# A change to a kernel

A Trainium2 kernel in raw Bass. Each change is traced through the code before it is run; then its result is given, and at the end why.

## The inputs

From the reference program:

~~~python
kernel_name = 'mk_seq_preln_d1_jaxref_r4_d938a2'
_drawn_inputs = setup_inputs
def setup_inputs(seed: int=0):
    np.random.seed(seed)
    _w = jnp.asarray
    def _L0_attn_setup():
        import jax, jax.numpy as jnp
        import numpy as np
        H = 1024
        D = H // 4
        key = jax.random.key(seed)
        k1, k2, k3, k4, k5 = jax.random.split(key, 5)
        x = jax.random.normal(k1, (4, 1024, H), dtype=jnp.float32)
        s_in = 1.0 / np.sqrt(H)
        Wqkv = jax.random.normal(k2, (H, 3 * D), dtype=jnp.float32) * s_in
        bqkv = jax.random.normal(k3, (3 * D,), dtype=jnp.float32) * 0.01
        Wo = jax.random.normal(k4, (D, H), dtype=jnp.float32) * (1.0 / np.sqrt(D))
        bo = jax.random.normal(k5, (H,), dtype=jnp.float32) * 0.01
        return {'x': x, 'Wqkv': Wqkv, 'bqkv': bqkv, 'Wo': Wo, 'bo': bo}
    _L0_attn_in = _L0_attn_setup()
    def _L0_ffn_setup():
        import jax, jax.numpy as jnp
        import numpy as np
        HID, INT, LAT, NE, K = (1024, 2048, 512, 8, 2)
        LN_EPS = 1e-05
        def _layernorm(x, gamma, beta):
            mu = jnp.mean(x, axis=-1, keepdims=True)
            var = jnp.var(x, axis=-1, keepdims=True)
            return (x - mu) * jax.lax.rsqrt(var + LN_EPS) * gamma + beta
        key = jax.random.key(seed)
        ks = jax.random.split(key, 8)
        s = lambda d: 1.0 / np.sqrt(d)
        return {'hidden_states': jax.random.normal(ks[0], (4, 512, HID), jnp.float32), 'gate_w': jax.random.normal(ks[1], (HID, NE), jnp.float32) * s(HID), 'up_w': jax.random.normal(ks[2], (HID, INT), jnp.float32) * s(HID), 'down_w': jax.random.normal(ks[3], (INT, HID), jnp.float32) * s(INT), 'fc1_w': jax.random.normal(ks[4], (HID, LAT), jnp.float32) * s(HID), 'fc2_w': jax.random.normal(ks[5], (LAT, HID), jnp.float32) * s(LAT), 'expert_w': jax.random.normal(ks[6], (LAT, LAT), jnp.float32), 'ln_gamma': jnp.ones((HID,), jnp.float32), 'ln_beta': jnp.zeros((HID,), jnp.float32)}
    _L0_ffn_in = _L0_ffn_setup()
    _d = {'L0_attn_x': _L0_attn_in['x'], 'L0_attn_Wqkv': _L0_attn_in['Wqkv'], 'L0_attn_bqkv': _L0_attn_in['bqkv'], 'L0_attn_Wo': _L0_attn_in['Wo'], 'L0_attn_bo': _L0_attn_in['bo'], 'L0_ffn_gate_w': _L0_ffn_in['gate_w'], 'L0_ffn_up_w': _L0_ffn_in['up_w'], 'L0_ffn_down_w': _L0_ffn_in['down_w'], 'L0_ffn_fc1_w': _L0_ffn_in['fc1_w'], 'L0_ffn_fc2_w': _L0_ffn_in['fc2_w'], 'L0_ffn_expert_w': _L0_ffn_in['expert_w'], 'L0_ffn_ln_gamma': _L0_ffn_in['ln_gamma'], 'L0_ffn_ln_beta': _L0_ffn_in['ln_beta']}
    _x0 = _d['L0_attn_x']
    _d['L0_attn_x'] = jax.random.normal(jax.random.fold_in(jax.random.key(seed), 1), (2, 2048, 1024), dtype=_x0.dtype)
    del _x0
    return _d
def setup_inputs(seed=0):
    import zlib
    import numpy as np
    out = dict(_drawn_inputs(seed))
    spreads = {'L0_ffn_ln_gamma': (1.0, 0.2), 'L0_ffn_ln_beta': (0.0, 0.1)}
    factors = {'L0_attn_bqkv': 4.043, 'L0_attn_bo': 5.323}
    for name, (base, spread) in spreads.items():
        noise = np.random.default_rng([zlib.crc32(name.encode()), seed]).standard_normal(out[name].shape)
        drawn = base * np.exp(spread * noise) if base else spread * noise
        out[name] = jnp.asarray(drawn.astype(out[name].dtype))
    for name, factor in factors.items():
        out[name] = (out[name] * factor).astype(out[name].dtype)
    return out
~~~

## The kernel

This version passes the check below. Parts that the changes do not touch are left out, as marked.

~~~python
from contextlib import ExitStack
import concourse.bass as bass
from concourse import mybir
ALU = mybir.AluOpType
ACT = mybir.ActivationFunctionType
AX = mybir.AxisListType
F32 = mybir.dt.float32
F32R = mybir.dt.float32r
I32 = mybir.dt.int32
H = 1024
S = 2048
NB = 2
# ... lines 13 to 16 left out
NBK = 4
PER = 140
UP = (1, 2, 6, 3, 7, 5, 4)
DOWN = [(1, 2, 6, 3, 7, 4, 5)] * 3 + [(1, 2, 6, 7, 4, 5, 3)]
LAST = NBK * PER - 10
ORDER = (1, 0)
class Event:
    def __init__(self, sem, keys, by=1, parts=1):
        self.sem, self.by, self.parts, self.n = sem, by, parts, 0
# ... lines 26 to 31 left out
    def up(self, key):
        assert self.keys[self.n // self.parts] == key, (key, self.keys[self.n // self.parts])
        self.n += 1
        return self.sem, self.by
# ... lines 36 to 38 left out
    def up(self):
        self.n += 1
        return self.sem, 1
# ... lines 42 to 45 left out
        self.eng, self.met = eng, {}
    def wait_ge(self, sem, value):
        if self.met.get(id(sem), 0) < value:
            self.met[id(sem)] = value
            self.eng.wait_ge(sem, value)
# ... lines 51 to 77 left out
def layer(nc, x, wqkv, bqkv, wo, bo, gate, upw, down0, down1, expt, fc2, gamma, beta, quad_c,
          x1d, x2d, qd, kd, vd, e2d, ups, downs, out):
    ctx = ExitStack()
    with ctx:
        def sem(name):
            return ctx.enter_context(nc.semaphore(name))
        def ev(name, keys, by=1, parts=1):
            return Event(sem(name), keys, by, parts)
        def dma(name, keys, parts=1):
            return Event(sem(name), keys, 16, parts)
        def sb(name, shape, kb, dt=F32):
            return nc.alloc_sbuf_tensor_at(name, shape, dt, offset=BASE + int(kb * KB))
# ... lines 90 to 135 left out
        pb = [sb(f"pb{i}", [128, 4, 256], kb) for i, kb in enumerate((128, 132, 136, 140, 188))]
        pt = [[sb(f"pt{b}{p}", [128, 16, 256], 64 + 32 * b + 16 * p, F32R) for p in range(2)] for b in range(2)]
        prob = sb("prob", [128, 2048], 128)
        qs = [sb("q0", [128, 2, 2, 256], 136, F32R), sb("q1", [128, 2, 2, 256], 140, F32R)]
        woh = sb("woh", [128, 2, 1024], 144, F32R)
        wol = sb("wol", [128, 2, 1024], 152, F32R)
        aT = [sb("ath", [128, 2, 256], 160, F32R), sb("atl", [128, 2, 256], 162, F32R)]
# ... lines 143 to 149 stand in the diff
        x2n = {13: [x2c[:, 0:8, 128:256], x2c[:, 8:16, 128:256]]}
        for C in range(16):
            if C != 13:
                x2n[C] = [t[:, :] for t in (x2t if C < 13 else x2e if C == 14 else xt)]
        bob = sb("bob", [128, 1024], 188)
        wos = sb("wos", [128, 2, 1024], 192)
        xq = {(a, u): sb(f"xq{a}{u}", [128, 4, 512], 16 * u + 8 * a) for a in range(2) for u in range(2)}
        def xbuf(name, kb):
            return [sb(name + p, [128, 4, 512], kb + d, F32R) for p, d in (("h", 0), ("l", 8))]
        xopA, xopB, xopC = xbuf("xopA", 112), xbuf("xopB", 192), xbuf("xopC", 164)
        xop_first = {(0, 1): xbuf("xop01", 16), (0, 2): xbuf("xop02", 64)}
        xop_next = {1: xbuf("xop1", 92), 2: xbuf("xop2", 72)}
        hq = {"11": sb("hq11", [128, 10, 512], 92), "12": sb("hq12", [128, 10, 512], 32),
              "21": sb("hq21", [128, 10, 512], 52), "22": sb("hq22", [128, 10, 512], 72)}
# ... lines 164 to 169 stand in the diff
        hlast = [pair(f"hz{i}", spare[10 + i]) for i in range(10)]
        stageF = [sb(f"stf{i}", [128, 512], 208 + 2 * i) for i in range(3)]
        gam = sb("gam", [128, 1024], 132)
        bet = sb("bet", [128, 1024], 160)
        oq = {n: sb(n, [128, 4, 512], kb) for n, kb in (("o11", 136), ("oe", 144), ("o21", 152), ("ox", 172))}
        xia, xib = sb("xia", [128, 16, 256], 112), sb("xib", [128, 16, 256], 136)
        xr = [sb("xr0", [128, 1024], 164), sb("xr1", [128, 1024], 168)]
# ... lines 177 to 188 left out
        PREP = prep_steps()
        PT_DVE = [(0, 1), (0, 3), (1, 0), (1, 2), (15, 0), (15, 2), (31, 0), (31, 2)]
        GS = range(32)
        PAIRS = range(16)
        QUARTERS = range(4)
        TURN = {K: [K + 3] for K in range(LAST - 3)}
        for i, s in enumerate((41, 43, 45, 47, 49, 51, 53, 58, 59, 60)):
# ... lines 196 to 204 stand in the diff
        H_SUMS = {}
        for n in range(NBK):
            fin = n == NBK - 1
            for s in range(70):
                H_SUMS[n, s] = [(name, c) for c in range(10) for name, at in
                                (("S2", 3 + 6 * c // 5), ("S4", 14 + c if fin else 14 + 11 * c // 10),
                                 ("S3", 19 + c if fin else 24 + 13 * c // 10)) if at == s]
# ... lines 212 to 223 left out
        p_s = ev("p_s", [(g, kb) for g in GS for kb in QUARTERS])
        p_pv = ev("p_pv", [(C, d) for C in PAIRS for d in range(2)])
# ... lines 226 to 239 left out
        a_exp = ev("a_exp", [(g, kb) for g in GS for kb in QUARTERS])
        a_pt = ev("a_pt", [(g, u) for g in GS for u in QUARTERS])
        a_at = ev("a_at", [(C, d) for C in PAIRS for d in range(2)])
        a_w = ev("a_w", WSEQ)
        a_x = ev("a_x", XKEYS)
# ... lines 245 to 270 left out
        v_stt = ev("v_stt", [(C, u) for C in PAIRS for u in QUARTERS])
# ... lines 272 to 280 left out
        v_x = ev("v_x", [k for k in XKEYS if k not in X_POOL])
# ... lines 282 to 289 left out
        v_w = ev("v_w", W_DVE)
# ... lines 291 to 309 left out
        g_w = ev("g_w", [K for K in WSEQ if K not in W_DVE])
        g_x = ev("g_x", X_POOL)
# ... lines 312 to 318 left out
        d_cst = dma("d_cst", [0], 2)
        d_xh = dma("d_xh", [0], 4)
        d_xi = [dma(f"d_xi{i}", [c for c in range(8) if c % 2 == i], 4) for i in range(2)]
        d_st = [dma(f"d_st{i}", STG[i::5]) for i in range(5)]
        d_e2 = dma("d_e2", range(4), 2)
        d_pb = [dma(f"d_pb{b}", [k for i in range(b, 40, 5) for k in ([(i, 0), (i, 1)] if i >= 20 else [(i, 1)])])
                for b in range(5)]
        d_ps = [dma(f"d_ps{b}", range(b, 40, 5)) for b in range(5)]
        d_ksp = dma("d_ksp", range(4), 2)
        d_vsp = dma("d_vsp", range(4), 2)
        d_qsp = dma("d_qsp", range(8), 2)
        d_q = [dma(f"d_q{i}", range(i, 16, 2)) for i in range(2)]
        d_bo = dma("d_bo", [0])
        d_wo = dma("d_wo", [0])
        d_sh = [dma(f"d_sh{h}", [g for g in GS if h == 0 or g in (1, 15, 17, 31)], 4) for h in range(2)]
        d_kl = [dma(f"d_kl{kb}", [0], 2) for kb in range(4)]
        d_vl = [dma(f"d_vl{d}", [0], 2) for d in range(2)]
# ... lines 336 to 344 stand in the diff
        d_out = [dma(f"d_out{t}", list(range(NBK - 1)) + [(NBK - 1, hh) for hh in range(2 if t < 4 else 1)])
                 for t in range(8)]
        def stg_lo(k):
            return v_stg[k] if k in v_stg else g_stg[k]
        def slab_lo(c, j):
            return v_slab[c, j] if (c, j) in v_slab else g_slab[c, j]
        def prep_done(i, k=2):
            return v_prep[i, k] if i % 3 == 2 else g_prep[i, k]
        def pt_lo(g, u):
            return v_pt[g, u] if (g, u) in v_pt else g_pt[g, u]
        def w_lo(K):
            return v_w[K] if K in v_w else g_w[K]
# ... lines 357 to 376 left out
        def pe_slot(K):
            n, k = divmod(K, PER)
# ... lines 379 to 382 left out
        def s_freed(g, kb):
            return v_stt[(g - 3) // 2, kb] if g in (15, 31) and kb >= 2 else a_exp[g, kb]
        def tok(g):
            return 2048 * ORDER[g // 16] + 128 * (g % 16)
        def rows(n, u):
            return 2048 * ORDER[n // 2] + 1024 * (n % 2) + 512 * u
        def land(g):
            return pland[g % 2 if g < 31 else 2]
# ... lines 391 to 398 left out
        def x2_of(n, u):
            return (XI[0], xib)[u] if n == 0 else xia
        x_at = {1: (0, 0), 2: (1, 0), 6: (0, 0), 3: (1, 1), 7: (0, 1), 5: (0, 0), 4: (1, 0)}
        x_sums = {"T3": ((0, 1), (1, 1), (0, 1), ALU.subtract), "T2": ((0, 0), (0, 1), (0, 0), ALU.add),
                  "T4": ((1, 0), (0, 0), (1, 0), ALU.subtract), "T1": ((0, 0), (1, 1), (0, 0), ALU.subtract)}
        h_of = {1: "11", 2: "12", 6: "11", 3: "12", 7: "11", 4: "22", 5: "21"}
        h_sums = {"S1": ("21", "21", "22", ALU.add), "S2": ("11", "21", "11", ALU.subtract),
                  "S4": ("12", "12", "11", ALU.subtract), "S3": ("11", "22", "11", ALU.subtract)}
        def xop_of(n, p):
            if p in (1, 2):
# ... lines 409 to 415 stand in the diff
            if hh == 0:
                return oq["o11" if t < 4 else "o21"][:, t % 4, :]
            return oq["oe" if (t < 4) == (n == NBK - 1) else "ox"][:, t % 4, :]
        def up_bank(n, s):
            return ((4, 5, 6, 0, 1, 2, 3) if n else range(7))[s % 7]
        def stg_parts(k):
# ... lines 422 to 444 left out
        def pt_parts(g, u):
            src = land(g)[:, :].rearrange("p (i s b) -> p s i b", i=4, b=32)[:, 4 * u:4 * u + 4]
            hi, lo = (pt[g // 2 % 2][p][:, 4 * u:4 * u + 4, 128 * (g % 2):128 * (g % 2) + 128]
                      .rearrange("p s (i b) -> p s i b", b=32) for p in range(2))
            return hi, lo, src
        def at_parts(d):
# ... lines 451 to 457 stand in the diff
        def hop_parts(n, i):
            hi, lo = hslot(n, i)
            return hi[:, :], lo[:, :], hq[h_of[DOWN[n][i // 10]]][:, i % 10, :]
        block = ctx.enter_context(nc.Block())
        @block.sync
        def _(eng):
# ... lines 464 to 477 left out
            def prep_load(i):
# ... lines 479 to 484 left out
                if c < 10:
                    eng.dma_start(pb[b][:, :, :], upw[c][:, :, cols]).then_inc(*d_pb[b].up((i, 1)))
# ... lines 487 to 510 left out
            def qload(C):
                qc = 8 * ORDER[C // 8] + C % 8
                w.wait_ge(*d_qsp[qc // 2])
                eng.dma_start(qs[C % 2][:, :, :, :].rearrange("p l d c -> p (l d c)").bitcast(F32),
                              qd[qc].rearrange("p l d c -> p (l d c)")).then_inc(*d_q[C % 2].up(C))
            def shuffle(g):
                for h in (g - 1, g - 2):
# ... lines 518 to 523 stand in the diff
                    w.wait_ge(*stg_lo(("w", 2, 0)))
                n = 16 // halves(g)
                for h in range(halves(g)):
                    w.wait_ge(*v_tp[g, 4 * (h + 1) // halves(g) - 1])
                    for i in range(4):
                        eng.dma_start(land(g)[:, 512 * i + 32 * n * h:512 * i + 32 * n * (h + 1)],
                                      pturn[32 * i:32 * i + 32, :].rearrange("p (k s) -> p k s", k=4)
                                      [:, :, 32 * n * h:32 * n * (h + 1)]).then_inc(*d_sh[h].up(g))
            def xload(C):
                for i in range(2):
# ... lines 534 to 538 left out
                    else:
                        w.wait_ge(*v_stt[C - 1, 2 * i + 1])
                    eng.dma_start(xt[i][:, :], xf[tok(g):tok(g) + 128, :]).then_inc(*d_x[i].up(g))
            def store1(C):
                for i in range(2):
                    g = 2 * C + i
                    w.wait_ge(*v_stt[C, 2 * i + 1])
                    eng.dma_start(x1d[tok(g):tok(g) + 128, :], x1t[i][:, :]).then_inc(*d_x1[i].up(g))
            def store2(C, i):
                g = 2 * C + i
                w.wait_ge(*g_x2[g])
                eng.dma_start(cut(C, x2d[tok(g):tok(g) + 128, :]), x2n[C][i]).then_inc(*d_x2[i].up(g))
            def load_k(kb):
                w.wait_ge(*p_s[15, kb])
# ... lines 553 to 555 left out
            def load_v(d):
                w.wait_ge(*p_pv[7, d])
# ... lines 558 to 609 left out
            def fetch(i):
                if i >= len(WSEQ):
                    return
                K = WSEQ[i]
                n, k = divmod(K, PER)
                p, c = (UP if k < 70 else DOWN[n])[k % 70 // 10], k % 10
                if k < 70 and p in (1, 2, 4):
                    src = upw[c][:, {1: 0, 2: 1, 4: 3}[p], :]
                elif k < 70:
                    src = ups[c][:, {7: 0, 3: 1, 5: 2, 6: 3}[p], :]
                elif p == 1:
                    src = down0[c][:, 0, :]
                elif p in (2, 3):
                    src = (down1[c] if c < 6 else e2d[c - 6])[:, p - 2, :]
# ... lines 624 to 630 stand in the diff
                for k in range(part, part + parts):
                    g = 8 * n + 4 * u + k
                    w.wait_ge(*d_x2[g % 2][g])
                load_cut(x2_of(n, u), d_in[u], (n, part + parts - 1), x2d[rows(n, u):rows(n, u) + 512, :],
                         4 * part, 4 * (part + parts))
            w.wait_ge(*p_s[1, 3])
# ... lines 637 to 642 stand in the diff
                            store2(pc - 1, k)
                if g == 15:
                    load_k(0)
                if g == 18:
                    shuffle(17)
                    for t in range(2):
                        store2(6, t)
                    load_v(1)
                if i == 0:
                    if g in (16, 32):
                        xload(pc)
                    if pc >= 1 and pc - 1 != 6:
                        store1(pc - 1)
                    if g not in (16, 32):
                        xload(pc)
                    if g < 32 and g != 16:
                        shuffle(g)
# ... lines 660 to 668 stand in the diff
                        w.wait_ge(*p_s[15, 3])
                        qload(9)
                        store1(6)
                    if g == 32:
                        fetch(3)
                else:
                    if g < 32 and g != 17:
                        shuffle(g)
                    if g == 15:
                        for kb in range(1, 4):
                            load_k(kb)
                        for t in range(2):
                            store2(5, t)
                    if g < 28 and g != 15:
# ... lines 683 to 690 stand in the diff
                        fetch(4)
                        fetch(5)
            def load_x1(n, t, buf):
                r = rows(n, 0) + 128 * t
                eng.dma_start(buf[:, :], x1d[r:r + 128, :]).then_inc(*d_xr[t].up(n))
            def store_out(n, t, buf):
                r = rows(n, 0) + 128 * t
                eng.dma_start(of[r:r + 128, :], buf[:, :]).then_inc(*d_out[t].up((n, 0) if n == NBK - 1 else n))
            def turnover(K):
                for k in TURN.get(K, ()):
                    fetch(WAT[k] + 3)
            for n in range(NBK):
                fin = n == NBK - 1
                for s in range(70):
                    turnover(PER * n + s)
                    if n == 0:
                        if s in (0, 2, 4, 6):
                            for u in range(4):
                                w.wait_ge(*v_stt[15, u])
                            w.wait_ge(*pt_lo(31, 2))
                            w.wait_ge(*pt_lo(31, 3))
                            load_x2(0, 1, s // 2)
# ... lines 713 to 729 left out
                for s in range(70):
                    if not (fin and s >= 63):
                        turnover(PER * n + 70 + s)
                    if not fin:
                        if s < 4:
                            w.wait_ge(*p_up[n, 69])
                            load_x2(n + 1, 0, s)
                        if 39 <= s < 43:
                            w.wait_ge(*v_t2[n + 1, 0, 7])
                            load_x2(n + 1, 1, s - 39)
                        if s in (40, 45):
# ... lines 741 to 743 left out
                            else:
                                w.wait_ge(*p_up[0, 59])
                                for i in range(2):
                                    w.wait_ge(*d_x1[i][30 + i])
                                    w.wait_ge(*d_x2[i][30 + i])
# ... lines 749 to 764 left out
            def store_half(t, hh, done):
                r, cols = rows(n, 0) + 128 * t, slice(512 * hh, 512 * hh + 512)
# ... lines 767 to 780 left out
        def _(eng):
            w = Waits(eng)
            def stage_hi(k):
                hi, _, src = stg_parts(k)
                w.wait_ge(*d_st[STG.index(k) % 5][k])
                eng.copy(hi, src).then_inc(*a_stg.up(k))
# ... lines 787 to 795 left out
            def slab_hi(c, j):
                hi, _, src = slab_parts(j)
# ... lines 798 to 800 left out
                eng.copy(hi, src).then_inc(*a_slab.up((c, j)))
            def exps(g):
# ... lines 803 to 808 left out
                for kb in range(4):
                    eng.activation(prob[:, 512 * kb:512 * kb + 512], ps[:, kb, :], ACT.Exp, bias=nm[:, 0:1],
                                   scale=1.0 / 16, accum_out=rs[:, kb:kb + 1]).then_inc(*a_exp.up((g, kb)))
            def pt_hi(g):
                for u in range(4):
                    hi, _, src = pt_parts(g, u)
                    w.wait_ge(*d_sh[u // 2 if halves(g) == 2 else 0][g])
                    if g >= 4:
                        w.wait_ge(*p_pv[g // 2 - 2, 1])
                    w.wait_ge(*p_v[7, 3, 7])
                    if g == 31:
                        w.wait_ge(*d_x2[0][26])
                        w.wait_ge(*d_x2[1][27])
                    eng.copy(hi, src).then_inc(*a_pt.up((g, u)))
            def at_hi(C, d):
                hi, _, src = at_parts(d)
                w.wait_ge(*p_pv[C, d])
                if C:
                    w.wait_ge(*p_wo[C - 1, 3])
                w.wait_ge(*d_qsp[7])
# ... lines 829 to 836 stand in the diff
                    w.wait_ge(*pe_slot(K - 3))
                elif K < LAST + 7:
                    w.wait_ge(*p_up[NBK - 1, 69])
                else:
                    w.wait_ge(*hop_at(NBK - 1, 5, 9))
                eng.copy(hi, src).then_inc(*a_w.up(K))
            def x_hi(n, p, j):
                hi, _, src = x_parts(n, p, j)
                w.wait_ge(*x_from(n, p, j))
                eng.copy(hi, src).then_inc(*a_x.up((n, p, j)))
            def hop_hi(n, i):
                hi, _, src = hop_parts(n, i)
# ... lines 849 to 862 left out
                eng.copy(hi, src).then_inc(*a_hop.up((n, i)))
            def turnover(K):
                for k in TURN.get(K, ()):
                    w_hi(k)
# ... lines 867 to 889 left out
            for c in range(8):
# ... lines 891 to 905 left out
                for ct in (2, 3, 0, 1):
                    hi, _, src = qk_parts(c, ct)
# ... lines 908 to 914 left out
                    eng.activation(hi, src, ACT.Identity, bias=bias[:, ct:ct + 1], scale=1.0).then_inc(*a_qk.up((c, ct)))
                for t in range(4):
# ... lines 917 to 919 left out
                    hi, _, src = v_parts(c, t)
                    w.wait_ge(*p_v[c, t, 7])
                    if c >= 4:
                        w.wait_ge(*d_vsp[c - 4])
                    if c == 0:
                        w.wait_ge(*d_e2[3])
# ... lines 926 to 931 stand in the diff
                if g == 17:
                    at_hi(pc, 1)
                if g == 2:
                    pt_hi(1)
                    exps(2)
                    w.wait_ge(*d_wo[0])
# ... lines 938 to 946 left out
                        pt_hi(g - 1)
                    if g % 2 == 0:
                        exps(g)
                if g in (16, 32):
                    pt_hi(g - 1)
                if g % 2 == 0:
# ... lines 953 to 974 stand in the diff
                    turnover(PER * n + s)
                    squared(n, s)
                    if s < 10:
                        w.wait_ge(*p_up[n, s])
                        eng.copy(hq["12"][:, s, :], ps[:, up_bank(n, s), :]).then_inc(*a_e.up((n, s)))
# ... lines 980 to 985 stand in the diff
                    elif 10 <= s < 14:
                        w.wait_ge(*v_t2[n, 1, 7])
                        x_hi(n, 6, s - 10)
                    if s in (19, 21, 23, 25):
                        if n:
                            w.wait_ge(*p_dn[n - 1, 69, 3])
                        else:
                            for i in range(2):
                                w.wait_ge(*d_x2[i][30 + i])
                                w.wait_ge(*d_x1[i][30 + i])
                                w.wait_ge(*g_x2[30 + i])
                        x_hi(n, 3, (s - 19) // 2)
                    if 31 <= s < 35:
                        w.wait_ge(*p_up[n, 29])
                        x_hi(n, 7, s - 31)
                    if 40 <= s < 44:
                        w.wait_ge(*p_up[n, 39])
                        x_hi(n, 5, s - 40)
                    if 50 <= s < 54:
                        w.wait_ge(*p_up[n, 49])
                        x_hi(n, 4, s - 50)
                    if s >= 67:
                        hop_hi(n, s - 67)
                for s in range(70):
# ... lines 1010 to 1022 left out
                    if not fin:
                        if s in (51, 53, 55, 57):
                            for c in (8, 9):
                                w.wait_ge(*hop_at(n, 7, c))
                            x_hi(n + 1, 1, (s - 51) // 2)
                        if s in (60, 62, 64, 66):
# ... lines 1029 to 1032 left out
                            x_hi(n + 1, 2, (s - 60) // 2)
# ... lines 1034 to 1068 left out
        def _(eng):
# ... lines 1070 to 1073 left out
            def low(parts, ready, done):
                hi, lo, src = parts
                w.wait_ge(*ready)
                eng.tensor_tensor(lo, src, hi.bitcast(F32), ALU.subtract).then_inc(*done)
# ... lines 1078 to 1139 left out
            def slab_low(c, j):
                low(slab_parts(j), a_slab[c, j], v_slab.up((c, j)))
# ... lines 1142 to 1164 left out
            def row_max(g, kb):
                w.wait_ge(*p_s[g, kb])
# ... lines 1167 to 1169 left out
            def neg_max(g):
                w.wait_ge(*v_mx[g, 3])
                if g:
                    w.wait_ge(*a_exp[g - 1, 3])
# ... lines 1174 to 1176 left out
            def turn_p(g, kb):
                w.wait_ge(*a_exp[g, kb])
# ... lines 1179 to 1184 left out
            def sums(g):
                w.wait_ge(*a_exp[g, 3])
                eng.reduce_sum(rs[:, 4:5], rs[:, 0:4], AX.X).then_inc(*v_sum.up(g))
                w.wait_ge(*v_sum[g])
                if g >= 8:
                    w.wait_ge(*v_stt[g // 2 - 4, 2 * (g % 2) + 1])
                eng.reciprocal(rinv[:, g % 8:g % 8 + 1], rs[:, 4:5]).then_inc(*v_rinv.up(g))
            def pt_low(g, u):
                low(pt_parts(g, u), a_pt[g, u], v_pt.up((g, u)))
            def at_low(C, d):
                low(at_parts(d), a_at[C, d], v_at.up((C, d)))
            def residual(C, u):
# ... lines 1197 to 1204 left out
                eng.scalar_tensor_tensor(x1t[i][:, cols], ps[:, wo_bank(C, u), :], rinv[:, g % 8:g % 8 + 1],
                                         xt[i][:, cols], ALU.mult, ALU.add).then_inc(*v_stt.up((C, u)))
                w.wait_ge(*v_stt[C, u])
                eng.bn_stats(st2[:, i, hh, :], x1t[i][:, cols]).then_inc(*v_st2.up((C, u)))
            ln2_last = [None]
            def ln2(C, *steps):
                for step in steps:
# ... lines 1212 to 1216 left out
                        w.wait_ge(*ln2_last[0])
                        if C:
                            w.wait_ge(*g_x2[2 * C - 1])
                        chain(eng.tensor_scalar(nm2[:, 0:2], mv2[:, :, 0], -1.0, None, ALU.mult))
                    elif step == 3:
                        ln2_last[0] = chain(eng.tensor_scalar(var2[:, 0:2], mv2[:, :, 1], EPS, None, ALU.add))
                    else:
# ... lines 1224 to 1230 stand in the diff
                low(x_parts(n, p, j), a_x[n, p, j], v_x.up((n, p, j)))
            def x_add(n, name, i):
                o, a, b, op = x_sums[name]
                js = slice(2 * i, 2 * i + 2)
                for j in (2 * i, 2 * i + 1):
                    if name == "T3":
                        w.wait_ge(*v_t2[n, 1, 4 + j])
# ... lines 1238 to 1274 left out
            def up_evac(n, s):
# ... lines 1276 to 1279 left out
                if p == 2:
                    w.wait_ge(*a_e[n, c])
                    if n == 0:
                        for g in (26, 27, 29):
                            w.wait_ge(*d_x2[g % 2][g])
# ... lines 1285 to 1298 left out
                elif p == 5:
# ... lines 1300 to 1302 left out
                    if n == 0:
                        w.wait_ge(*d_x2[0][28])
# ... lines 1305 to 1342 left out
            def hop_low(n, i):
                if (n, i) in v_hop:
                    low(hop_parts(n, i), a_hop[n, i], v_hop.up((n, i)))
            def w_low(K):
                for k in TURN.get(K, ()):
                    if k in v_w:
                        low(w_parts(k), a_w[k], v_w.up(k))
# ... lines 1350 to 1435 left out
            for k in STG_DVE[:3]:
                low(stg_parts(k), a_stg[k], v_stg.up(k))
            last = stats1(0, 0, 8)
            low(stg_parts(("f2", 1, 1)), a_stg["f2", 1, 1], v_stg.up(("f2", 1, 1)))
# ... lines 1440 to 1442 left out
            low(stg_parts(("f2", 2, 1)), a_stg["f2", 2, 1], v_stg.up(("f2", 2, 1)))
            diff1(0)
            low(stg_parts(("et", 3)), a_stg["et", 3], v_stg.up(("et", 3)))
# ... lines 1446 to 1452 left out
            for c in range(8):
# ... lines 1454 to 1494 left out
                for ct in (2, 3, 0, 1):
                    hi, lo, src = qk_parts(c, ct)
                    w.wait_ge(*a_qk[c, ct])
                    eng.scalar_tensor_tensor(lo, src, bias[:, ct:ct + 1], hi.bitcast(F32), ALU.add, ALU.subtract
                                             ).then_inc(*v_qk.up((c, ct)))
                for t in range(4):
                    if c < 7 and t == 3:
                        slab_low(c + 1, 0)
                    low(v_parts(c, t), a_v[c, t], v_v.up((c, t)))
# ... lines 1504 to 1523 left out
            for g in range(2, 34):
# ... lines 1525 to 1574 left out
                    if g == 33:
                        ln2(14, 14)
                    if g != 17:
                        at_low(pc, 1)
                if g < 32 and g != 17:
                    sums(g)
                if g == 31:
# ... lines 1582 to 1587 stand in the diff
                fin = n == NBK - 1
                for s in range(70):
                    w_low(PER * n + s)
                    if s >= 10:
                        up_evac(n, s)
                    if n == 0:
                        if 5 <= s < 9:
# ... lines 1595 to 1606 left out
                    else:
# ... lines 1608 to 1613 left out
                        if 10 <= s < 14:
                            x_low(n, 6, s - 10)
# ... lines 1616 to 1622 left out
                    if n:
                        if s in (19, 21, 23, 25):
                            x_low(n, 3, (s - 19) // 2)
                        if 31 <= s < 35:
                            x_low(n, 7, s - 31)
                        if s in (36, 37):
                            x_add(n, "T1", s - 36)
                        if 40 <= s < 44:
                            x_low(n, 5, s - 40)
                    if 50 <= s < 54:
                        x_low(n, 4, s - 50)
# ... lines 1634 to 1637 left out
                for s in range(63 if fin else 70):
                    w_low(PER * n + 70 + s)
# ... lines 1640 to 1647 left out
                    else:
# ... lines 1649 to 1653 left out
                        if s in (51, 53, 55, 57):
                            x_low(n + 1, 1, (s - 51) // 2)
                        if s in (60, 62, 64, 66):
                            x_low(n + 1, 2, (s - 60) // 2)
# ... lines 1658 to 1728 left out
        def _(eng):
            w = Waits(eng)
            def low(parts, ready, done):
                hi, lo, src = parts
                w.wait_ge(*ready)
                eng.tensor_tensor(lo, src, hi.bitcast(F32), ALU.subtract).then_inc(*done)
            def stage_low(k):
                low(stg_parts(k), a_stg[k], g_stg.up(k))
            def slab_low(c, j):
                low(slab_parts(j), a_slab[c, j], g_slab.up((c, j)))
# ... lines 1739 to 1761 left out
            def pt_low(g, *us):
                for u in us:
                    low(pt_parts(g, u), a_pt[g, u], g_pt.up((g, u)))
            def norm2(C, i):
                g = 2 * C + i
                w.wait_ge(*v_rs2[C])
                w.wait_ge(*v_stt[C, 2 * i + 1])
                if g >= 2:
                    w.wait_ge(*d_x2[i][g - 2])
                if C == 14:
                    w.wait_ge(*p_pv[14, 1])
# ... lines 1773 to 1782 left out
            def w_low(K):
                low(w_parts(K), a_w[K], g_w.up(K))
            def turnover(K):
                for k in TURN.get(K, ()):
                    if k in g_w:
                        w_low(k)
            def x_low(n, p, j):
                low(x_parts(n, p, j), a_x[n, p, j], g_x.up((n, p, j)))
# ... lines 1791 to 1836 left out
            for g in range(2, 34):
# ... lines 1838 to 1853 left out
                    eng.tensor_tensor(wol[:, :, :], wos[:, :, :], woh[:, :, :].bitcast(F32), ALU.subtract
                                      ).then_inc(*g_wo.up(0))
                if g == 16:
                    norm2(6, 0)
                    norm2(6, 1)
                if g == 18:
# ... lines 1860 to 1873 stand in the diff
                if g == 31:
                    xadd(pc)
            for n in range(NBK):
                fin = n == NBK - 1
                for s in range(70):
                    turnover(PER * n + s)
                    if n == 0:
                        if 5 <= s < 9:
                            x_low(0, 2, s - 5)
                        if s in (3, 4):
                            norm2(15, s - 3)
                        if 14 <= s < 18:
                            x_low(0, 6, s - 14)
                        if s in (19, 21, 23, 25):
                            x_low(0, 3, (s - 19) // 2)
                        if 31 <= s < 35:
                            x_low(0, 7, s - 31)
# ... lines 1891 to 1900 left out
                        if 40 <= s < 44:
                            x_low(0, 5, s - 40)
# ... lines 1903 to 1906 left out
                for s in range(63 if fin else 70):
                    turnover(PER * n + 70 + s)
                    for at, i in HOPS[n]:
                        if at == s and (n, i) in g_hop:
                            low(hop_parts(n, i), a_hop[n, i], g_hop.up((n, i)))
# ... lines 1912 to 1957 left out
        def _(eng):
# ... lines 1959 to 2003 left out
            def s_unit(g, kb):
# ... lines 2005 to 2016 left out
                ins.then_inc(*p_s.up((g, kb)))
# ... lines 2018 to 2062 left out
            def pv(C, d):
# ... lines 2064 to 2068 left out
                else:
                    w.wait_ge(*v_stt[C - 1, 3 * d])
                w.wait_ge(*(v_v[7, 3] if C < 8 else d_vl[d][0]))
                for u in range(4):
                    for i in range(2):
                        w.wait_ge(*pt_lo(2 * C + i, u))
# ... lines 2075 to 2077 left out
                ins.then_inc(*p_pv.up((C, d)))
# ... lines 2079 to 2089 left out
            def wo_free(C, u):
                bank = wo_bank(C, u)
                if bank in (2, 3):
                    w.wait_ge(*a_exp[2 * C + 3, bank])
                elif bank in (4, 5):
                    w.wait_ge(*freed[bank])
                    freed[bank] = v_stt[C, u]
# ... lines 2097 to 2107 left out
                    for d in range(2):
                        wo_half(C, u, d)
            def up_mm(n, s):
                bank, p = up_bank(n, s), UP[s // 10]
                wv = [a[:, :].rearrange("p (j c) -> p j c", j=4) for a in w_of(PER * n + s)]
                hi, lo = xop_of(n, p)
                w.wait_ge(*w_lo(PER * n + s))
# ... lines 2115 to 2121 stand in the diff
                    w.wait_ge(*v_o[n - 1, 5, "oe", s - 3])
                for j in range(4):
                    w.wait_ge(*x_lo(n, p, j))
                    ins = mm3(ps[:, bank, :], wv[0][:, j, :], wv[1][:, j, :], hi[:, j, :], lo[:, j, :], j == 0, j == 3)
                ins.then_inc(*p_up.up((n, s)))
            for g in range(2, 34):
                pc = g // 2 - 1
                if g == 17:
                    pv(pc, 1)
                if g < 32 and g not in (16, 18):
                    for u in range(4):
                        s_unit(g, u)
                if g % 2 == 0:
                    if pc >= 1:
                        for u in range(4):
                            wo_unit(pc - 1, u)
# ... lines 2138 to 2150 stand in the diff
                w.wait_ge(*v_g[0])
                if u:
                    for j in range(4):
                        w.wait_ge(*x_lo(n, 7, j))
                    w.wait_ge(*v_m8[n, 0])
                else:
                    w.wait_ge(*v_t2[n, 0, 7])
                    w.wait_ge(*(v_o[n - 1, 4, "o21", 3] if n else v_stt[15, 2]))
# ... lines 2159 to 2176 left out
            def down_mm(n, s, ts):
# ... lines 2178 to 2181 left out
                w.wait_ge(*hop_lo(n, s))
                for t in ts:
                    if c == 0:
                        w.wait_ge(*down_freed(n, i, t))
                    tk = slice(128 * t, 128 * t + 128)
                    ins = mm3(ps[:, 4 * (i % 2) + t, :], hh[:, tk], hl[:, tk], ah[:, :], al[:, :], c == 0, c == 9)
                    if c == 9 or t == ts[-1]:
# ... lines 2189 to 2195 stand in the diff
                    if s in (23, 47):
                        gate_sum(n, s // 47)
                for s in range(63 if n == NBK - 1 else 70):
                    down_mm(n, s, range(4))
            for ts in ((0, 1), (2,), (3,)):
                for s in range(63, 70):
                    down_mm(NBK - 1, s, ts)
def kernel(**inputs):
# ... lines 2204 to 2213 left out
    up = interleave(_np.concatenate([v["L0_ffn_up_w"], v["L0_ffn_fc1_w"]], axis=1))
    dn = v["L0_ffn_down_w"]
    lay = {
# ... lines 2217 to 2222 left out
        "upw": up.reshape(128, 2, 4, 2, 10, 128).transpose(4, 0, 3, 1, 2, 5).reshape(10, 128, 4, 512),
# ... lines 2224 to 2238 left out
    for name, shape in (("x1d", (4096, 1024)), ("x2d", (4096, 1024)), ("qd", (16, 128, 2, 2, 256)),
# ... lines 2240 to 2246 left out
~~~

## The check

Each version is built for the chip and then run in the instruction-level simulator with its race detector on. The run must end, and the outputs must be finite and agree with the reference within bounds. A version can fail by a data race, a semaphore race, a deadlock, NaN or inf, wrong values, a read of memory that it has not written, or a refusal by the build. The simulator fills memory that was never written with NaN and refuses most reads of bytes that still belong to an earlier tile.

## Change 1, to the kernel above

~~~diff
--- before.py
+++ after.py
@@ -143,7 +143,7 @@
         xt = [sb("x0", [128, 1024], 164), sb("x1", [128, 1024], 168)]
         x1t = [sb("x10", [128, 1024], 172), sb("x11", [128, 1024], 176)]
         pturn = sb("pturn", [128, 2048], 180)
-        pland = [sb("pland0", [128, 2048], 208), sb("pland1", [128, 2048], 200), sb("pland2", [128, 2048], 136)]
+        pland = [sb("pland0", [128, 2048], 208), sb("pland1", [128, 2048], 200), sb("pland2", [128, 2048], 64)]
         x2t = [sb("x20", [128, 1024], 192), sb("x21", [128, 1024], 196)]
         x2c = sb("x2c", [128, 16, 256], 96)
         x2e = [sb("x2e0", [128, 1024], 80), sb("x2e1", [128, 1024], 92)]
@@ -164,6 +164,8 @@
         def pair(name, kb):
             return [sb(name + p, [128, 512], kb + d, F32R) for p, d in (("h", 0), ("l", 2))]
         hring = [pair(f"hr{i}", 192 + 4 * i) for i in range(3)]
+        wfirst = [pair(f"wf{i}", 84 + 4 * i) for i in range(2)]
+        stageW = [sb(f"stw{i}", [128, 512], 136 + 2 * i) for i in range(2)]
         wring = [pair(f"wr{i}", kb) for i, kb in enumerate((180, 184, 128))]
         spare = [0, 4, 8, 12, 16, 20, 24, 76, 52, 56, 28, 112, 116, 120, 124, 84, 72, 60, 64, 68]
         wlast = [pair(f"wz{i}", spare[i]) for i in range(10)]
@@ -196,9 +198,9 @@
             TURN.setdefault(LAST - 60 + s, []).append(LAST + i)
         WSEQ = [0, 1, 2] + [k for K in sorted(TURN) for k in TURN[K]]
         WAT = {K: i for i, K in enumerate(WSEQ)}
-        W_DVE = [K for K in WSEQ if K >= LAST and K % 2]
+        W_DVE = [0, 1] + [K for K in WSEQ if K >= LAST and K % 2]
         XKEYS = [(n, p, j) for n in range(NBK) for p in UP for j in range(4)]
-        X_POOL = [k for k in XKEYS if k[0] == 0 and k[1] != 4]
+        X_POOL = [k for k in XKEYS if k[0] == 0 and k[1] not in (1, 4)]
         HOPS = [hop_order(n) for n in range(NBK)]
         HOPKEYS = [(n, i) for n in range(NBK) for _, i in HOPS[n]]
         H_POOL = [(n, i) for n in range(NBK - 1) for s, i in HOPS[n] if 36 <= s < 60 and s % 2 == 0]
@@ -336,9 +338,11 @@
         d_x = [dma(f"d_x{i}", range(i, 32, 2)) for i in range(2)]
         d_x1 = [dma(f"d_x1{i}", range(i, 32, 2)) for i in range(2)]
         d_x2 = [dma(f"d_x2{i}", range(i, 32, 2)) for i in range(2)]
-        d_in = [dma(f"d_in{u}", [(0, 3)] * (u == 0) + [(n, k) for n in range(1 - u, NBK) for k in range(4)], 4)
+        d_in = [dma(f"d_in{u}", [(n, k) for n in range(1 - u, NBK) for k in range(4)], 4)
                 for u in range(2)]
-        d_sf = [dma(f"d_sf{i}", WSEQ[i::3]) for i in range(3)]
+        d_xf = dma("d_xf", [0], 4)
+        d_wf = [dma(f"d_wf{i}", [0]) for i in range(2)]
+        d_sf = [dma(f"d_sf{i}", [K for K in WSEQ[i::3] if K >= 2]) for i in range(3)]
         d_gate = dma("d_gate", [0])
         d_gb = dma("d_gb", [0, 1])
         d_xr = [dma(f"d_xr{t}", range(NBK)) for t in range(8)]
@@ -409,7 +413,7 @@
                 return xop_next[p] if n else xop_first[n, p]
             return xopA if p in (6, 7, 4) else xopB if n else xopC
         def w_of(K):
-            return wlast[K - LAST] if K >= LAST else wring[K % 3]
+            return wlast[K - LAST] if K >= LAST else wfirst[K] if K < 2 else wring[K % 3]
         def hslot(n, i):
             return hlast[i - 60] if n == NBK - 1 and i >= 60 else hring[(70 * n + i) % 3]
         def o_of(n, t, hh):
@@ -451,7 +455,7 @@
             return aT[0][:, d, :], aT[1][:, d, :], ps[:, 6 + d, 0:256]
         def w_parts(K):
             hi, lo = w_of(K)
-            return hi[:, :], lo[:, :], stageF[WAT[K] % 3][:, :]
+            return hi[:, :], lo[:, :], (stageW[K] if K < 2 else stageF[WAT[K] % 3])[:, :]
         def x_parts(n, p, j):
             hi, lo = xop_of(n, p)
             return hi[:, j, :], lo[:, j, :], xq[x_at[p]][:, j, :]
@@ -518,6 +522,8 @@
                     if h >= 0 and land(h) is land(g):
                         w.wait_ge(*pt_lo(h, 2))
                         w.wait_ge(*pt_lo(h, 3))
+                if g == 31:
+                    w.wait_ge(*p_pv[14, 1])
                 if g == 0:
                     w.wait_ge(*slab_lo(7, 4))
                     w.wait_ge(*slab_lo(7, 5))
@@ -624,7 +630,7 @@
                 else:
                     src = downs[c][:, {5: 0, 7: 1, 4: 2, 6: 3}[p], :]
                 w.wait_ge(*pt_lo(30, 3))
-                if i >= 3:
+                if i >= 5:
                     w.wait_ge(*w_lo(WSEQ[i - 3]))
                 eng.dma_start(stageF[i % 3][:, :], src).then_inc(*d_sf[i % 3].up(K))
             def load_x2(n, u, part, parts=1):
@@ -637,6 +643,10 @@
             qload(2)
             for g in range(2, 34):
                 i, pc = g % 2, g // 2 - 1
+                if g == 31:
+                    w.wait_ge(*p_s[29, 3])
+                    for K in range(2):
+                        eng.dma_start(stageW[K][:, :], upw[K][:, 0, :]).then_inc(*d_wf[K].up(0))
                 if i == 1 and g not in (17, 19, 33) and pc >= 1:
                     for k in range(2):
                         if pc - 1 not in (5, 6):
@@ -660,9 +670,6 @@
                     if g == 18:
                         for t in range(2):
                             store2(7, t)
-                    if g == 30:
-                        w.wait_ge(*pt_lo(29, 3))
-                        load_x2(0, 0, 0, 4)
                     if g == 16:
                         load_v(0)
                         shuffle(16)
@@ -683,8 +690,7 @@
                         w.wait_ge(*p_s[g, 3])
                         qload(g // 2 + 2)
                     if g == 31:
-                        for k in range(3):
-                            fetch(k)
+                        fetch(2)
                     if g == 33:
                         for t in range(2):
                             store2(14, t)
@@ -829,8 +835,10 @@
                 eng.copy(hi, src).then_inc(*a_at.up((C, d)))
             def w_hi(K):
                 hi, _, src = w_parts(K)
-                w.wait_ge(*d_sf[WAT[K] % 3][K])
-                if K < 3:
+                w.wait_ge(*(d_wf[K][0] if K < 2 else d_sf[WAT[K] % 3][K]))
+                if K < 2:
+                    w.wait_ge(*p_pv[14, 1])
+                elif K < 5:
                     for h in range(2):
                         w.wait_ge(*d_sh[h][31])
                 elif K < LAST:
@@ -926,6 +934,15 @@
                     eng.copy(hi, src).then_inc(*a_v.up((c, t)))
                     if c == 7 and t <= 1:
                         exps(t)
+            def first_x2():
+                w.wait_ge(*pt_lo(29, 3))
+                for i in range(2):
+                    for g in (2 + i, 24 + i):
+                        w.wait_ge(*d_x2[i][g])
+                for i in range(4):
+                    eng.dma_start(x2_of(0, 0)[32 * i:32 * i + 32, :, :],
+                                  x2d[rows(0, 0):rows(0, 0) + 512, 256 * i:256 * i + 256]
+                                  .rearrange("(g b) h -> b g h", b=32)).then_inc(*d_xf.up(0))
             pt_hi(0)
             for g in range(2, 34):
                 pc = g // 2 - 1
@@ -953,22 +970,23 @@
                     if g == 18:
                         pt_hi(17)
                         exps(18)
-                    if g == 32:
-                        w.wait_ge(*p_s[31, 3])
-                        for j in range(4):
-                            x_hi(0, 1, j)
                     at_hi(pc, 0)
-                    if g == 32:
-                        w_hi(0)
+                    if g == 30:
+                        first_x2()
                     if g == 16:
                         exps(16)
                 else:
                     if g == 33:
                         at_hi(pc, 1)
-                        w_hi(1)
                         w_hi(2)
                     if g in (15, 31):
                         pt_hi(g - 1)
+                    if g == 31:
+                        w.wait_ge(*p_s[31, 3])
+                        w_hi(0)
+                        for j in range(4):
+                            x_hi(0, 1, j)
+                        w_hi(1)
             for n in range(NBK):
                 fin = n == NBK - 1
                 for s in range(70):
@@ -980,6 +998,8 @@
                     if n == 0:
                         if 5 <= s < 9:
                             w.wait_ge(*p_pv[14, 1])
+                            w.wait_ge(*pt_lo(31, 2))
+                            w.wait_ge(*pt_lo(31, 3))
                             x_hi(0, 2, s - 5)
                         if 14 <= s < 18:
                             x_hi(0, 6, s - 14)
@@ -1224,7 +1244,7 @@
                         ln2_last[0] = rsqrt(step - 4, var2[:, 0:2], rst2[:, 0:2], tmp2[:, 0:2], ln2_last[0],
                                             v_rs2.up(C) if step == 14 else None)
             def turn2(n, u, j):
-                w.wait_ge(*d_in[u][n, 3])
+                w.wait_ge(*(d_in[u][n, 3] if n or u else d_xf[0]))
                 eng.transpose(xq[j // 4, u][:, j % 4, :].rearrange("p (g b) -> p g b", b=32),
                               x2_of(n, u)[:, :, 32 * j:32 * j + 32]).then_inc(*v_t2.up((n, u, j)))
             def x_low(n, p, j):
@@ -1582,6 +1602,10 @@
                     w.wait_ge(*p_s[31, 3])
                     for j in range(4):
                         turn2(0, 0, j)
+                    low(w_parts(0), a_w[0], v_w.up(0))
+                    for j in range(4):
+                        x_low(0, 1, j)
+                    low(w_parts(1), a_w[1], v_w.up(1))
             for u in range(4):
                 residual(15, u)
             for n in range(NBK):
@@ -1860,14 +1884,9 @@
                     pt_low(17, *range(4))
                     norm2(7, 0)
                     norm2(7, 1)
-                if g == 32:
-                    for j in range(4):
-                        x_low(0, 1, j)
-                    w_low(0)
                 if g == 33:
                     norm2(14, 0)
                     norm2(14, 1)
-                    w_low(1)
                     w_low(2)
                 if g in (15, 31):
                     pt_low(g - 1, *range(4))
@@ -2115,7 +2134,7 @@
                 if s >= 7:
                     w.wait_ge(*up_freed(n, s - 7))
                 elif n == 0:
-                    w.wait_ge(*(a_exp[31, s] if s < 4 else v_stt[15, (0, 1, 3)[s - 4]]))
+                    w.wait_ge(*(a_exp[31, s] if s < 2 else v_stt[14, s] if s < 4 else v_stt[15, (0, 1, 3)[s - 4]]))
                 elif s < 3:
                     w.wait_ge(*v_o[n - 1, 4, "o21", s])
                 else:
@@ -2138,13 +2157,16 @@
                     if g == 18:
                         for u in range(4):
                             s_unit(g, u)
+                    if g == 32:
+                        up_mm(0, 0)
+                        up_mm(0, 1)
                     pv(pc, 0)
                     if g == 16:
                         for u in range(4):
                             s_unit(g, u)
                 elif g != 17:
                     pv(pc, 1)
-            up_mm(0, 0)
+            up_mm(0, 2)
             for u in range(4):
                 wo_unit(15, u)
             def gate_shares(n, u):
@@ -2189,7 +2211,7 @@
                         ins.then_inc(*p_dn.up((n, s, t)))
             for n in range(NBK):
                 for s in range(70):
-                    if n or s:
+                    if n or s >= 3:
                         up_mm(n, s)
                     if s in (0 if n else 9, 43):
                         gate_shares(n, int(s == 43))
~~~

### Trace

1. Hunks in order.
- `pland2` moves from 136 to 64 KB.
- New `wfirst` covers 84-92 and new `stageW` covers 136-140.
- `W_DVE` gains 0 and 1; `X_POOL` loses product 1.
- `d_in[0]` loses its (0, 3) key. `d_xf` and `d_wf` are new, and `d_sf` drops K<2.
- `w_of` and `w_parts` select the new buffers.
- `shuffle(31)` gains a wait for `p_pv[14,1]`, and the `fetch` guard becomes `i >= 5`.
- Sync issues two `stageW` loads at g=31, loses the first x2 load, and keeps only `fetch(2)` at g=31.
- `w_hi` waits change. ACT gets `first_x2` at g=30 and the w/x hi copies at g=31. `x_hi(0,2)` gains waits.
- `turn2` uses `d_xf`. DVE takes the lows at g=31, and Pool loses them.
- `up_mm(0,0)` and `(0,1)` move before `pv(15,0)`, and `(0,2)` moves before `wo_unit(15)`. The bank waits change to match.

2. `pland2`, 8 KB, is 64-72, inside `pt[0][0]` (64-80). g=31 uses `pt[31//2%2]` = `pt[1]`; `pt[0]` last serves pair 14 (g=28, 29). Can the shuffle overwrite live P? The added `w.wait_ge(*p_pv[14, 1])` precedes the DMAs, and that pv follows pv(14,0) on PE. The next owner is `xop02h` (64-72), written by `x_hi(0,2)`. It now waits `pt_lo(31,2)` and `pt_lo(31,3)`. Shares 0 and 2 are DVE's, 1 and 3 are Pool's, so the last count of each engine covers all four readers.

3. `stageW`: 136-138 and 138-140, inside `qs[0]` (136-140). The last even pair is 14, read by s_unit 28 and 29, and the wait is `p_s[29, 3]`. The last qload is for C=15 (g=27), which goes to `qs[1]`. The next writer is `load_x2(0,1,0)` into `xib` (136-152). It has no wait for `w_lo`. It does wait `v_stt[15,u]`. `residual(15,u)` follows both `low(w_parts(...))` on DVE, a strict FIFO by the Trainium skill's VectorE and TensorE queue notes, and those lows waited on `a_w`. Neither ACT's nor DVE's read is left open.

4. `wfirst`: 84-88 and 88-92, inside `pt[0][1]` (80-96). ACT waits `p_pv[14,1]` before `w_hi(0)`, and DVE's low waits `a_w`. `x2e0` is 80-84 and `x2e1` is 92-96, with no overlap. `hq22` (72-92) reaches these bytes only in up evacuation. That runs from s=10, behind products issued after `up_mm(0,1)`; PE matmuls complete in order.

5. `first_x2`. The source rows are 2048..2559, which are tok(0..3), so `d_x2[i][2+i]` covers the stores. Where is `XI[0]`? Its definition is left out. The waits `pt_lo(29,3)` and `d_x2[i][24+i]` match a 192-208 buffer over `x2t` (last used by C=12) and `pland1` (last used by g=29). The old load waited `pt_lo(29,3)` too; the added store waits are stricter. Shapes: destination [32,16,256], source b=32, g=16, h=256, four DMAs. `d_xf` has parts=4, so `turn2` waits for 64, the whole total. The issue is from ACT, which is a legal HWDGE queue.

6. Can ACT hang in it? store2(12) is issued on sync at g=29 before shuffle(29), whereas pt(29) needs shuffle(29). pv(14,0), already awaited by `at_hi(14,0)`, also needs pt(29). No cycle.

7. DMA event keys: `d_in[0]` now starts at (1,0), which matches `load_x2(1,0,0)`. WSEQ starts 0,1,2,3. `d_sf[0]` starts at 3, `d_sf[1]` at 4 and `d_sf[2]` at 2, matching fetch(2), fetch(3), fetch(4). stageF slots 0 and 1 are unused before fetches 3 and 4, so the `i >= 5` guard loses nothing; fetch(5) reuses slot 2 after `w_lo(2)`. `pt_lo(30,3)` guards `pland0`.

8. Ring: K=3 goes to 180 and K=4 to 184, both over `pturn`; K=2 goes to 128, over `prob`. `elif K < 5` waits both `d_sh[h][31]`. No earlier K occupied these slots now, so dropping `pe_slot` for 3 and 4 is sound. K=5 waits `pe_slot(2)`.

9. Compute event order: `a_w` is 0,1,2 on ACT (g=31, 31, 33). `v_w` is 0,1 on DVE and `g_w` starts at 2 on Pool. `v_x` now begins with (0,1,j), produced at g=31, and `g_x` begins with (0,2,j). ACT order w0,x,w1 matches DVE order w0,x,w1. The body of `x_lo` is left out.

10. Deadlock at g=31. DVE waits `a_w[0]`, ACT waits `p_pv[14,1]`, and PE may wait `v_stt[13,3]`. Could that residual come after the DVE block? `at_low(pc,1)` at g=31 stands before the block and itself needs `p_pv[14,1]`, so the cycle cannot be new. `sums(31)`, also before it, needs `a_exp[31,3]`. ACT's `exps(31)` line is left out; the printed tail has only even exps after `pt_hi`. DVE's `pt_low(31,0/2)` place is left out as well; if it stood before the block, ACT's x_hi would wait on turn2 ahead of `pt_hi(31)`. ACT's `if g in (16, 32): pt_hi(g - 1)` suggests g=32, but that stays unproved.

11. Sync in shuffle(31) waits for PE's pv(14,1). That pv needs pt 28 and 29 and residual 13, whose loads and shuffles sync has issued already. store2(13) also precedes it. PE at g=32 waits for DVE's g=31 block, which needs nothing of PE's g=32.

12. PSUM: up banks 0 and 1 wait `a_exp[31,0]` and `a_exp[31,1]`. Banks 2 and 3 hold wo(14,2) and wo(14,3), by `s_freed` and `wo_free`, and now wait `v_stt[14,2]` and `v_stt[14,3]`. Banks 4, 5, 6 keep their `v_stt[15,...]` waits. `up_mm(0,2)` needs `w_lo(2)`: Pool runs norm2(14) then w_low(2), and neither depends on wo_unit(15). pv(15,1), issued before `up_mm(0,2)`, frees DVE's `at_low(15,1)` and ACT's `at_hi(15,1)`. The loop runs `if n or s >= 3`, so each of 0,1,2 is issued once.

13. xop01 (16-32) is now written in part by DVE, after `p_s[31,3]`. The next sum overwriting xq00, `T2`, sits in DVE's `x_add`, the engine that now does `x_low(0,1)`; some of its lines are left out.

14. No printed fault remains. The riskiest access is the g=31 landing in `pland2` at 64, closed by `w.wait_ge(*p_pv[14, 1])` before it and the `pt_lo(31,2/3)` waits after it. Residual risk lies in unseen DVE order at g=31 and in `XI[0]`. The forecast is a pass.

Verdict before the run: it passes the check (chance of passing: 77 in 100).

### Result

The version passed the check. It also gave the right result on a Trainium2 chip.

## Why change 1 passed

A near version failed with a semaphore race:

~~~text
SemaphoreRace: Activation (I-3207) waits for semaphore $232 d_wf >= 16, which can be met by SP (I-971) (incremented it to 16) and also by SP (I-972) (incremented it to 32): on hardware the wait may pass after either.
~~~

From that version to this one:

~~~diff
--- before.py
+++ after.py
@@ -342,5 +342,5 @@
                 for u in range(2)]
         d_xf = dma("d_xf", [0], 4)
-        d_wf = dma("d_wf", [0, 1])
+        d_wf = [dma(f"d_wf{i}", [0]) for i in range(2)]
         d_sf = [dma(f"d_sf{i}", [K for K in WSEQ[i::3] if K >= 2]) for i in range(3)]
         d_gate = dma("d_gate", [0])
@@ -647,5 +647,5 @@
                     w.wait_ge(*p_s[29, 3])
                     for K in range(2):
-                        eng.dma_start(stageW[K][:, :], upw[K][:, 0, :]).then_inc(*d_wf.up(K))
+                        eng.dma_start(stageW[K][:, :], upw[K][:, 0, :]).then_inc(*d_wf[K].up(0))
                 if i == 1 and g not in (17, 19, 33) and pc >= 1:
                     for k in range(2):
@@ -836,5 +836,5 @@
             def w_hi(K):
                 hi, _, src = w_parts(K)
-                w.wait_ge(*(d_wf[K] if K < 2 else d_sf[WAT[K] % 3][K]))
+                w.wait_ge(*(d_wf[K][0] if K < 2 else d_sf[WAT[K] % 3][K]))
                 if K < 2:
                     w.wait_ge(*p_pv[14, 1])
~~~

The easiest place to break is the new pair of stage loads. Sync issues both back to back, `for K in range(2)`, with no wait between them, into `stageW[0]` and `stageW[1]`. ACT's `w_hi(0)` copies `stageW[0]` while the second load may still be in flight.

The line that keeps this right is `d_wf = [dma(f"d_wf{i}", [0]) for i in range(2)]`. Each load raises its own semaphore, `then_inc(*d_wf[K].up(0))`, and `w_hi` waits `d_wf[K][0]`, so 16 on one semaphore can come only from that load.

The near version had one `dma("d_wf", [0, 1])`. Its message says the ACT wait for `d_wf >= 16` can be met by SP (I-971) or SP (I-972), likely the loads for K=0 and K=1. The message gives the checker's rule: a wait must not be open to either of two unordered increments. The Trainium skill's DMA page gives the chip's reason: a DMA's engines finish independently, so two DMAs in flight on one semaphore can fill the count before the first has landed. The near version on a chip: not run.

Elsewhere, `p_s[29, 3]` frees `q0` for `stageW`, `p_pv[14, 1]` frees `pt[0]` for `wfirst` and `pland2`, and `d_xf[0]` asks for all 64 of its four DMAs.

The trace in hindsight. Steps 2 to 4 and 12 carry the forecast: the buffers' earlier readers and the banks are closed with printed lines.

The gap is `d_wf`. Step 1 names it and step 3 treats only buffer reuse; step 7 checks `d_in` and `d_sf` and passes over the two unordered loads, the place where the near version failed. The outcome was reached without that reason.

Step 5 inferred the span of `XI[0]`, and steps 9, 10 and 13 left unseen lines open. The simulator pass settles for the simulated run that no deadlock or race arises from DVE's order at g=31 or from the `XI[0]` load. The correct chip result is a separate observation and proves no ordering.

To carry over. When a change issues two DMAs with no wait between them and a consumer waits for the first alone, check that each raises its own semaphore.
